# A change to a kernel

A Trainium2 kernel in raw Bass. Each change is traced through the code before it is run; then its result is given, and at the end why.

## The inputs

The reference program's inputs, by name, type and shape:

~~~text
L0_attn_query: float32 [2, 512, 256]
L0_attn_w_q: float32 [256, 2048]
L0_attn_b_q: float32 [2048]
L0_attn_w_k: float32 [256, 2048]
L0_attn_b_k: float32 [2048]
L0_attn_w_v: float32 [256, 2048]
L0_attn_b_v: float32 [2048]
L0_attn_w_o: float32 [2048, 256]
L0_attn_b_o: float32 [256]
L0_ffn_wg_router: float32 [32, 256]
L0_ffn_w_gate: float32 [32, 256, 176]
L0_ffn_w_up: float32 [32, 256, 176]
L0_ffn_w_down: float32 [32, 176, 256]
L0_ffn_ws_gate: float32 [256, 352]
L0_ffn_ws_up: float32 [256, 352]
L0_ffn_ws_down: float32 [352, 256]
L0_c: float32 [2, 256]
L0_wmod: float32 [256, 1536]
L1_attn_Wq: float32 [192, 256]
L1_attn_Wk: float32 [192, 256]
L1_attn_Wv: float32 [384, 256]
L1_attn_Wa: float32 [6, 256]
L1_attn_Wb: float32 [6, 256]
L1_attn_A_log: float32 [6]
L1_attn_dt_bias: float32 [6]
L1_attn_conv_q_w: float32 [192, 1, 4]
L1_attn_conv_k_w: float32 [192, 1, 4]
L1_attn_conv_v_w: float32 [384, 1, 4]
L1_attn_Wg: float32 [384, 256]
L1_attn_norm_w: float32 [64]
L1_attn_Wo: float32 [256, 384]
L1_ffn_gate_w: float32 [32, 256]
L1_ffn_w_gate_up: float32 [32, 256, 352]
L1_ffn_w_down: float32 [32, 176, 256]
L1_ffn_ws_gate_up: float32 [256, 704]
L1_ffn_ws_down: float32 [352, 256]
L1_c: float32 [2, 256]
L1_wmod: float32 [256, 1536]
~~~

## The kernel

This version passes the check below. Parts that the changes do not touch are left out, as marked.

~~~python
from contextlib import ExitStack, contextmanager
import numpy as np
import concourse.bass as bass
import concourse.mybir as mybir
F32 = mybir.dt.float32
BF16 = mybir.dt.bfloat16
F16 = mybir.dt.float16
I32 = mybir.dt.int32
ALU = mybir.AluOpType
ACT = mybir.ActivationFunctionType
X = mybir.AxisListType.X
P = 128
B, T, D = 2, 512, 256
TOK = B * T
NT = TOK // P
TB = T // P
KT = D // P
NMOD = 6 * D
HEADS, HD = 16, 128
SCALE = float(HD) ** -0.5
E, TOPK, F = 32, 6, 176
FH = F // 2
# ... lines 23 to 30 left out
SB = SLOTS // P
DH, DK, DV = 6, 32, 64
QKV = DH * (2 * DK + DV)
CH = 96
NCH = QKV // CH
TAPS = 4
LEVELS = [2, 4, 8, 16, 32, 64]
NEG = -1.0e30
CF = {}
# ... lines 40 to 44 left out
CF_W = _at
# ... lines 46 to 50 left out
CB_W = _at
def constants():
    i = np.arange(P)
    cf = np.zeros((P, CF_W), np.float32)
# ... lines 55 to 66 left out
    cb = np.zeros((P, CB_W), np.float32)
# ... lines 68 to 76 left out
def stage(nc, *names, gathers=0):
    NAMES["stage"] = NAMES.get("stage", 0) + 1
    guards = [nc.semaphore(f"{n}_s{NAMES['stage']}") for n in names]
    sems = [g.__enter__() for g in guards]
    SEMS.append((gathers, guards, sems))
    yield sems
def renew(nc):
    with nc.Block() as block:
        @block.sync
        def _(sp):
            for n, _, sems in SEMS:
                for s in sems[n:]:
                    sp.sem_clear(s)
    for n, guards, _ in reversed(SEMS):
# ... lines 91 to 93 left out
class Steps:
    def __init__(self, engine, sem, base=0):
        self.engine, self.sem, self.base, self.n = engine, sem, base, 0
    def __call__(self, ins):
        ins.then_inc(self.sem, 1)
        self.n += 1
        self.engine.wait_ge(self.sem, self.base + self.n)
NAMES = {}
# ... lines 102 to 170 stand in the diff
        self.nc, self.k, self.layer, self.shift, self.banks = nc, k, layer, shift, banks
        self.moments, self.root, self.shaped, self.scaled, self.hT_full, self.hT_used = sems
        self.st = ctx.enter_context(sbuf(nc, "st", [P, NT, 6], F32))
        self.mv = ctx.enter_context(sbuf(nc, "mv", [P, NT, 2], F32))
        self.rt = ctx.enter_context(sbuf(nc, "rt", [P, NT], F32))
    def vector_moments(self, step, half):
# ... lines 177 to 185 left out
    def scalar_root(self, act, half):
        s = slice(half * TB, (half + 1) * TB)
        act.wait_ge(self.moments, half + 1)
        self.nc.scalar.activation(self.rt[:, s], self.rt[:, s], ACT.Sqrt).then_inc(self.root, 1)
    def vector_scale(self, dve, step, half):
# ... lines 191 to 195 left out
        for t in tiles:
            last = v.tensor_scalar(k.h[:, t], k.x[:, t], self.mv[:, t, 0:1], self.rt[:, t:t + 1],
                                   ALU.subtract, ALU.mult)
            if t % 2:
                step(last)
                for u in (t - 1, t):
                    v.tensor_tensor(k.h[:, u], k.h[:, u], k.mod[:, self.layer, half, (self.shift + 1) * D:
                                                                (self.shift + 2) * D], ALU.mult).then_inc(self.shaped, 1)
    def gpsimd_shift(self, pool, half):
        k = self.k
        for t in range(half * TB, (half + 1) * TB):
            pool.wait_ge(self.shaped, t + 1)
            self.nc.gpsimd.tensor_tensor(k.h[:, t], k.h[:, t], k.mod[:, self.layer, half, self.shift * D:
                                                                     (self.shift + 1) * D], ALU.add
                                         ).then_inc(self.scaled, 1)
    def tensor_transpose(self, pe, half):
        if half:
            pe.wait_ge(self.hT_used, KT)
        for kt in range(KT):
# ... lines 215 to 217 left out
                    pe.wait_ge(self.scaled, t + 1)
                last = self.nc.tensor.transpose(self.k.ps[:, self.banks[kt], q * P:(q + 1) * P],
                                                self.k.h[:, t, kt * P:(kt + 1) * P], self.k.identf)
            last.then_inc(self.hT_full, 1)
    def scalar_evacuate(self, act, half):
        for kt in range(KT):
# ... lines 224 to 254 stand in the diff
    with stage(nc, *names) as sems, ExitStack() as ctx:
        (w0_in, w1_in, bias_in, pj0_full, pj1_full, pj0_used, pj1_used, s_full, max_done, p_done, sums_inv,
         p_scaled, t0_full, t1_full, t0_used, t1_used, o_full, o_used) = sems
        w_in = [w0_in, w1_in]
        pj_full, pj_used = [pj0_full, pj1_full], [pj0_used, pj1_used]
        def sb(name, shape, dt=F32):
            return ctx.enter_context(sbuf(nc, name, shape, dt))
# ... lines 262 to 275 left out
        with nc.Block() as block:
            @block.sync
            def _(sp):
                sp.dma_start(bias[:], k.ins["b_qkv"]).then_inc(bias_in, 16)
                for h in range(2):
                    sp.dma_start(w[:, h], k.ins["w_qkv"][h]).then_inc(w_in[h], 16)
                def load(h, slot):
                    sp.wait_ge(pj_full[1], 3 * (h - 1))
                    sp.dma_start(w[:, slot], k.ins["w_qkv"][bass.ds(h, 1)].rearrange("o p a b c -> (o p) a b c")
                                 ).then_inc(w_in[slot], 16)
# ... lines 286 to 289 left out
            def _(pe):
                pe.wait_ge(bias_in, 16)
                fill = [0, 0]
                def project(h, slot, parts, banks=(0, 1)):
                    if "q" in parts:
                        pe.wait_ge(w_in[slot], 8 * (h - slot) + 16)
# ... lines 296 to 384 left out
            def _(dve):
# ... lines 386 to 391 left out
                def maxima(h, b):
                    u = 2 * h + b
                    for n, tiles in enumerate(s_banks):
                        dve.wait_ge(s_full, 3 * u + n + 1)
                        for q, col in tiles:
                            last = nc.vector.tensor_reduce(nmax[:, b, q:q + 1], k.ps[:, S0 + n, col:col + (q + 1) * P],
                                                           axis=X, op=ALU.max, negate=True)
# ... lines 399 to 429 left out
            def _(pool):
                def scale(h, b):
# ... lines 432 to 440 left out
            def _(act):
# ... lines 442 to 494 left out
class AttentionOut:
    NAMES = ["b_in", "y_full", "y_used"]
    def __init__(self, nc, k, ctx, sems, attn, wo):
        self.nc, self.k, self.attn, self.wo = nc, k, attn, wo
        self.b_in, self.y_full, self.y_used = sems
        self.bo = ctx.enter_context(sbuf(nc, "bo", [P, D], F32))
        self.y = ctx.enter_context(sbuf(nc, "y", [P, 2, D], F32))
# ... lines 502 to 513 left out
    def vector_tile(self, dve, step, t, bank):
        v, k, y = self.nc.vector, self.k, self.y[:, t % 2]
        if t == 0:
            dve.wait_ge(self.b_in, 16)
        dve.wait_ge(self.y_full, t + 1)
        step(v.tensor_tensor(y, k.ps[:, bank, 0:D], self.bo[:], ALU.add))
        dve.sem_inc(self.y_used, 1)
        step(v.tensor_tensor(y, y, k.mod[:, 0, t // TB, 2 * D:3 * D], ALU.mult))
        step(v.tensor_tensor(k.x[:, t], k.x[:, t], y, ALU.add))
# ... lines 523 to 530 left out
class DeltaOut:
    NAMES = ["w_in", "n_in", "sq_done", "sum_done", "root_done", "w_done", "og_done", "t_full", "t_used", "y_full",
             "y_used"]
    NJ = DH * DV // P
    def __init__(self, nc, k, ctx, sems, gate, o_all):
        self.nc, self.k, self.gate, self.o_all = nc, k, gate, o_all
# ... lines 537 to 556 left out
    def vector_before(self, dve, step, half):
# ... lines 558 to 563 left out
        step(v.tensor_reduce(ms, self.sq[:, half * TB:(half + 1) * TB].rearrange("p t (h d) -> p t h d", d=DV),
                             axis=X, op=ALU.add))
# ... lines 566 to 582 left out
    def transpose(self, pe, t):
        pe.wait_ge(self.og_done, t + 1)
        if t >= 2:
            pe.wait_ge(self.t_used, t - 1)
        for j in range(self.NJ):
            last = self.nc.tensor.transpose(self.k.ps[:, 2 + t % 2, j * P:(j + 1) * P],
                                            self.o_all[:, t, j * P:(j + 1) * P], self.k.identf)
        last.then_inc(self.t_full, 1)
# ... lines 591 to 603 left out
    def vector_tile(self, dve, step, t, bank):
        v, k, y = self.nc.vector, self.k, self.y[:, t % 2]
        dve.wait_ge(self.y_full, t + 1)
        step(v.tensor_tensor(y, k.ps[:, bank, 0:D], k.mod[:, 1, t // TB, 2 * D:3 * D], ALU.mult))
        dve.sem_inc(self.y_used, 1)
        step(v.tensor_tensor(k.x[:, t], k.x[:, t], y, ALU.add))
def route_stage(nc, k, n, h_dram, Residual, *residual_buffers):
# ... lines 611 to 616 left out
    with stage(nc, *names) as sems, stage(nc, *Norm.NAMES) as norm_sems, \
# ... lines 618 to 628 left out
        rep = sb("rep", [P, NT, E + 2])
# ... lines 630 to 646 left out
        gate = sb("sgate", [P, 2, T])
# ... lines 648 to 650 left out
        before, ones = k.cb[:, slice(*CB["before"])], k.cb[:, slice(*CB["ones"])]
        LOGITS, TABLE, GUB, YB = 0, 1, 2, 6
        units = [(half, c, at, w) for half in range(2) for c, (at, w) in enumerate(FS_CHUNKS)]
        norm = Norm(nc, k, ctx, norm_sems, n, 3, (LOGITS, TABLE))
        residual = Residual(nc, k, ctx, residual_sems, *residual_buffers)
        with nc.Block() as block:
            @block.sync
            def _(sp):
                residual.sync_loads(sp)
                sp.dma_start(wr[:], k.ins[f"router{n}"]).then_inc(w_in, 16)
                sp.dma_start(wgu[:], k.ins[f"ws_gu{n}"]).then_inc(ws_in, 16)
                for c, (at, w) in enumerate(FS_CHUNKS):
                    sp.dma_start(wd[0:w, c], k.ins[f"ws_down{n}"][at:at + w, :]).then_inc(ws_in, 16)
                sp.wait_ge(norm.scaled, NT)
                sp.dma_start(h_dram.rearrange("(t p) d -> p t d", p=P), k.h[:]).then_inc(h_out, 16)
                sp.wait_ge(h_out, 16)
            @block.tensor
            def _(pe):
# ... lines 669 to 724 left out
            def _(act):
# ... lines 726 to 751 left out
                for t in range(NT):
# ... lines 753 to 755 left out
                    nc.scalar.activation(rhs[:, t % HOTS], hot_a[:, t % HOTS], ACT.Copy,
                                         scale=k.cf[:, CF["token"][0] + t:CF["token"][0] + t + 1]).then_inc(rhs_done, 1)
            @block.gpsimd
            def _(pool):
                residual.gpsimd_before(pool)
                norm.gpsimd_shift(pool, 0)
                norm.gpsimd_shift(pool, 1)
                for m, (half, c, at, w) in enumerate(units):
                    pool.wait_ge(gate_done, m + 1)
                    nc.gpsimd.tensor_tensor(ac[0:w, c, half * T:(half + 1) * T], gate[0:w, m % 2], up[0:w, m % 2],
                                            ALU.mult).then_inc(act_done, 1)
            @block.vector
            def _(dve):
# ... lines 769 to 781 left out
                if n == 1:
                    step(v.tensor_reduce(gx[:, :, 0:GROUPS], lg[:].rearrange("p t (g e) -> p t g e", g=GROUPS),
                                         axis=X, op=ALU.max))
# ... lines 785 to 854 left out
def expert_stage(nc, k, n, h_dram, y_dram):
# ... lines 856 to 859 left out
    XS = min(2, GU)
    WS = 4
    nb = -(-cap // P)
    rows = min(cap, P)
# ... lines 864 to 867 left out
    with stage(nc, *names, gathers=2) as sems, ExitStack() as ctx:
        (x0_in, x1_in, w0_in, w1_in, w2_in, w3_in, ids_done, xT0_full, xT1_full, xT0_used, xT1_used, gu_full,
         gate_done, act_done, y_full, y_done, y0_out, y1_out, zero_done, zero_out, ids_seen) = sems
        w_in, x_in, y_out = [w0_in, w1_in, w2_in, w3_in], [x0_in, x1_in], [y0_out, y1_out]
# ... lines 872 to 876 left out
        ids = sb("ids", [P, XS, SB], I32)
        xe = sb("xe", [P, XS, SB, D])
        xT = sb("xT", [P, XS, KT, SLOTS])
        gate = sb("gate", [FH, 2, cap])
# ... lines 881 to 884 left out
        with nc.Block() as block:
            @block.sync
            def _(sp):
# ... lines 888 to 899 left out
            def _(pool):
                nc.gpsimd.memset(zero[:], 0.0).then_inc(zero_done, 1)
                def gather(g, slot):
                    nc.gpsimd.tensor_copy(ids[:, slot], k.table[:, bass.ds(g * SB, SB)]).then_inc(ids_done, 1)
                    pool.wait_ge(ids_done, g + 1)
                    pool.sem_inc(ids_seen, 1)
                    for s in range(SB):
                        nc.gpsimd.indirect_dma_start(
                            out=xe[:, slot, s], out_offset=None, in_=h_dram,
                            in_offset=bass.IndirectOffsetOnAxis(ap=ids[:, slot, s:s + 1], axis=0),
                        ).then_inc(x_in[slot], 16)
# ... lines 911 to 917 left out
            def _(pe):
                def transpose(turn, j):
                    g, slot = turn * GU + j, j % XS
                    pe.wait_ge(x_in[slot], turn * (16 * SB * GU // XS) + 16 * SB * (j // XS + 1))
                    for kt in range(KT):
                        pe.wait_ge(xT_used[kt], g + 1)
                        for s in range(SB):
                            last = nc.tensor.transpose(k.ps[:, XT + kt, s * P:(s + 1) * P],
                                                       xe[:, slot, s, kt * P:(kt + 1) * P], k.identf)
                        last.then_inc(xT_full[kt], 1)
                def gate_up(turn, i):
                    g, slot, col = turn * GU + i // per, (i // per) % XS, (i % per) * cap
                    pe.wait_ge(w_in[i % WS], turn * (32 * U // WS) + 32 * (i // WS + 1))
# ... lines 931 to 970 left out
            def _(act):
                def output(turn, i):
# ... lines 973 to 977 left out
                    nc.scalar.copy(yf, pf[:, 0:nb * D]).then_inc(y_done, 1)
                    act.wait_ge(y_done, e + 2)
                    act.dma_start(y_dram[bass.ds(e * cap, cap), :].rearrange("(s p) d -> p s d", p=rows),
                                  ye[0:rows, slot]).then_inc(y_out[slot], 16)
                act.wait_ge(zero_done, 1)
                act.dma_start(y_dram[E * cap:E * cap + 1, :], zero[:]).then_inc(zero_out, 16)
                act.sem_inc(xT_used[1], 1)
                act.sem_inc(y_done, 1)
                for s in y_out:
                    act.sem_inc(s, 16)
                def slots_on_chip(turn, j):
                    act.wait_ge(xT_full[1], turn * GU + j + 1)
                    nc.scalar.copy(xT[:, j % XS, 1], k.ps[:, XT + 1, 0:SLOTS]).then_inc(xT_used[1], 1)
                def gate_of(turn, i):
                    act.wait_ge(gu_full, turn * U + i + 1)
                    nc.scalar.activation(gate[:], k.ps[0:FH, GUB:GUB + 2, 0:cap], ACT.Silu).then_inc(gate_done, 1)
                def step(turn, i, last):
                    if per == 1 and not (last and i + 2 >= U):
                        slots_on_chip(turn, i + 2)
                    if per > 1 and i == U - 1 and not last:
                        slots_on_chip(turn, GU)
                    if not (last and i == U - 1):
                        gate_of(turn, i + 1)
                    output(turn, i)
# ... lines 1002 to 1013 left out
            def _(dve):
                dve.sem_inc(xT_used[0], 1)
                dve.sem_inc(act_done, 1)
# ... lines 1017 to 1023 left out
                def step(turn, i, last):
                    if per == 1 and not (last and i + 2 >= U):
                        slots_on_chip(turn, i + 2)
                    if per > 1 and i == U - 1 and not last:
                        slots_on_chip(turn, GU)
                    if not (last and i == U - 1):
                        act_of(turn, i + 1)
                for j in range(XS):
                    slots_on_chip(0, j)
                act_of(0, 0)
                with dve.Fori(0, turns - 1) as turn:
                    for i in range(U):
# ... lines 1036 to 1098 stand in the diff
            return ctx.enter_context(sbuf(nc, name, shape, dt))
        NGAB = DH * DV + 2 * DH
        wq = sb("wq", [P, KT, QKV])
        wg = sb("wg", [P, KT, NGAB])
        cw = sb("cw", [CH, NCH, TAPS])
        al = sb("al", [P, 2, DH])
        cv = sb("cv", [CH, 2, T])
        ab = sb("ab", [P, NT, 2 * DH])
        xa = sb("xa", [P, NT, DH])
        u = sb("u", [P, NT, DH])
        s = sb("s", [P, NT, DH])
        s2 = sb("s2", [P, NT, DH])
        pl = sb("pl", [P, NT, DH])
        sq = sb("sq", [P, NT, 2 * DH * DK])
# ... lines 1113 to 1118 stand in the diff
                sp.dma_start(wg[:], k.ins["w_gab"]).then_inc(w_in, 16)
                sp.dma_start(wq[:], k.ins["w_qkv1"]).then_inc(w_in, 16)
                sp.dma_start(cw[:], k.ins["conv"]).then_inc(v_in, 16)
                sp.dma_start(al[:, 0], k.ins["A_log"].partition_broadcast(P)).then_inc(v_in, 16)
# ... lines 1123 to 1136 stand in the diff
                        last = nc.tensor.matmul(k.ps[0:CH, XB + m % 2, :], wq[:, kt, c * CH:(c + 1) * CH],
                                                k.hT[:, kt, b * T:(b + 1) * T], start=kt == 0, stop=kt == KT - 1)
                    last.then_inc(x_full[m % 2], 1)
                def transpose(m):
                    pe.wait_ge(conv_done, m + 1)
                    if m >= 2:
                        pe.wait_ge(t_used, m - 1)
                    for q in range(TB):
# ... lines 1145 to 1163 stand in the diff
                nc.tensor.matmul(k.ps[:, CUM, 0:n], k.cf[:, slice(*CF["upto"])], gf, start=True, stop=True)
# ... lines 1165 to 1184 stand in the diff
                act.wait_ge(sq_done, 1)
                nc.scalar.activation(ss[:], ss[:], ACT.Sqrt).then_inc(root_done, 1)
                act.wait_ge(cum_full, 1)
                n = NT * DH
                nc.scalar.activation(cum[:].rearrange("p a t h -> p (a t h)"), k.ps[:, CUM, 0:2 * n], ACT.Exp)
                nc.scalar.activation(tot[:].rearrange("p t h -> p (t h)"), k.ps[0:DK, CUM, 2 * n:3 * n],
                                     ACT.Exp).then_inc(cum_done, 1)
            @block.vector
# ... lines 1193 to 1210 stand in the diff
                        if back < TAPS - 1:
                            step(ins)
# ... lines 1213 to 1218 stand in the diff
                step(v.tensor_tensor(s[:], s[:], u[:], ALU.mult))
                step(v.tensor_tensor(s2[:], s[:], s[:], ALU.mult))
                step(v.tensor_scalar(pl[:], s2[:], 1.0 / 17, None, ALU.mult))
                for d in (15, 13, 11, 9, 7, 5, 3):
                    step(v.scalar_tensor_tensor(pl[:], pl[:], 1.0 / d, s2[:], ALU.add, ALU.mult))
                step(v.scalar_tensor_tensor(pl[:], pl[:], 1.0, s[:], ALU.add, ALU.mult))
                step(v.tensor_scalar(xa[:], xa[:], 0.0, None, ALU.max))
                step(v.scalar_tensor_tensor(xa[:], pl[:], 2.0, xa[:], ALU.mult, ALU.add))
                v.scalar_tensor_tensor(g[:], xa[:], -1.0, al[:, 0].unsqueeze(1).broadcast_to([P, NT, DH]),
                                       ALU.mult, ALU.mult).then_inc(g_done, 1)
                dve.wait_ge(t_used, B * NCH)
# ... lines 1230 to 1244 left out
def delta_stage(nc, k, qkv, g, scl, tot, o_all):
# ... lines 1246 to 1254 left out
    with stage(nc, *names) as sems, ExitStack() as ctx:
        per = len(names) // B
        (l_full, l_used, r_full, r_used, prep_done, decay_done, y_done, lev_done, pool_step, s_step, s_zero) = (
            [sems[b * per + i] for b in range(B)] for i in range(per))
# ... lines 1259 to 1288 left out
        with nc.Block() as block:
            @block.gpsimd
            def _(pool):
# ... lines 1292 to 1294 left out
                def prepare(c, b):
# ... lines 1296 to 1308 left out
                    scaled(wr[b][:, :, DV:], k_at, DK, SKBG).then_inc(prep_done[b], 1)
# ... lines 1310 to 1334 left out
            def _(pe):
# ... lines 1336 to 1437 left out
            def _(act):
# ... lines 1439 to 1441 left out
                def right(c, b, i, out, src):
                    act.wait_ge(r_full[b], c * NRF + i + 1)
                    nc.scalar.activation(out, src, ACT.Copy).then_inc(r_used[b], 1)
                for b in range(B):
                    act.sem_inc(l_used[b], 1)
                    act.sem_inc(r_used[b], 1)
# ... lines 1448 to 1467 left out
            def _(dve):
                v = nc.vector
                with dve.Fori(0, TB) as c:
                    for b in range(B):
                        dve.wait_ge(l_used[b], c * NLF + 1)
                        gt = g[:, bass.ds(c + b * TB, 1)].rearrange("p o h -> p (o h)").unsqueeze(2)
                        v.tensor_tensor(gs[b], k.cf[:, slice(*CF["after"])].unsqueeze(1).broadcast_to([P, DH, P]),
                                        gt.broadcast_to([P, DH, P]), ALU.mult).then_inc(decay_done[b], 1)
# ... lines 1476 to 1494 left out
                    for b in range(B):
# ... lines 1496 to 1500 left out
                        v.tensor_tensor(state[b][:], state[b][:],
                                        k.ps[0:DK, bank(b, 1), 0:DH * DV].rearrange("p (h d) -> p h d", d=DV),
                                        ALU.add).then_inc(r_used[b], 1)
class Kernel:
    pass
def build(nc, ins, out):
# ... lines 1507 to 1509 left out
    k.ins = ins
    ctx = ExitStack()
    with ctx:
        def sb(name, shape, dt=F32):
            return ctx.enter_context(sbuf(nc, name, shape, dt))
        k.ps = ctx.enter_context(nc.psum_tensor("ps", [P, 8, 512], F32))
        k.x = sb("x", [P, NT, D])
        k.h = sb("h", [P, NT, D])
        k.hT = sb("hT", [P, KT, TOK])
        k.mod = sb("mod", [P, 2, B, NMOD])
        k.cf = sb("cf", [P, CF_W])
        k.cb = sb("cb", [P, CB_W], BF16)
        k.identf = k.cf[:, slice(*CF["ident"])]
        k.identb = k.cb[:, slice(*CB["ident"])]
        k.future = k.cb[:, slice(*CB["future"])]
        k.sh = sb("sh", [P, NT, D])
        k.slot = sb("slot", [P, NT, TOPK], I32)
        k.wk = sb("wk", [P, NT, TOPK])
        k.table = sb("table", [P, E * CAP[0] // P], I32)
# ... lines 1529 to 1536 stand in the diff
            with nc.Block() as block:
                @block.sync
                def _(sp):
                    sp.dma_start(wo[:], ins["w_o"]).then_inc(k.wo_in, 16)
# ... lines 1541 to 1549 stand in the diff
            gate = buf("gate_act", [P, NT, DH * DV])
            g = buf("g", [P, NT, DH])
            tot = buf("tot", [DK, NT, DH])
# ... lines 1553 to 1563 stand in the diff
    def rows(m, p=P):
        return np.ascontiguousarray(m.reshape(m.shape[0] // p, p, *m.shape[1:]).swapaxes(0, 1))
    o = {}
    o["cf"], o["cb"] = constants()
    o["x"] = rows(g["L0_attn_query"].reshape(TOK, D))
    for n in (0, 1):
        o[f"c{n}"] = rows(g[f"L{n}_c"].T)
        o[f"wmod{n}"] = rows(g[f"L{n}_wmod"])
    qkv = np.stack([g[f"L0_attn_w_{c}"].reshape(KT, P, HEADS, HD) for c in "qkv"])
# ... lines 1573 to 1594 left out
def kernel(**inputs):
# ... lines 1596 to 1599 left out
    ins = {n[3:]: nc.dram_tensor(n, v.shape, mybir.dt.from_np(v.dtype), kind="ExternalInput").ap()
# ... lines 1601 to 1606 left out
~~~

## The check

Each version is built for the chip and then run in the instruction-level simulator with its race detector on. The run must end, and the outputs must be finite and agree with the reference within bounds. A version can fail by a data race, a semaphore race, a deadlock, NaN or inf, wrong values, a read of memory that it has not written, or a refusal by the build. The simulator fills memory that was never written with NaN and refuses most reads of bytes that still belong to an earlier tile.

## Change 1, to the kernel above

~~~diff
--- before.py
+++ after.py
@@ -102,69 +102,50 @@
 def sbuf(nc, name, shape, dt=F32):
     NAMES[name] = NAMES.get(name, -1) + 1
     return nc.sbuf_tensor(f"{name}_{NAMES[name]}" if NAMES[name] else name, shape, dt)
-def load_stage(nc, k):
-    with stage(nc, "const_in", "c_in", "silu_done", "rep_done", "rows_full", "rows_used", "dve_step") as (
-            const_in, c_in, silu_done, rep_done, rows_full, rows_used, dve_step), ExitStack() as ctx:
-        ct = ctx.enter_context(sbuf(nc, "ct", [P, 2, KT, B], F32))
-        cs = ctx.enter_context(sbuf(nc, "cs", [P, 2, KT, B], F32))
-        rep = ctx.enter_context(sbuf(nc, "rep", [P, 2 * KT * B, P], F32))
-        wm = ctx.enter_context(sbuf(nc, "wm", [P, 2, KT, NMOD], F32))
-        sign = ctx.enter_context(sbuf(nc, "sign", [P, 2, B, D], F32))
-        with nc.Block() as block:
-            @block.sync
-            def _(sp):
-                for l in range(2):
-                    sp.dma_start(ct[:, l], k.ins[f"c{l}"]).then_inc(c_in, 16)
-                sp.dma_start(k.cf[:], k.ins["cf"]).then_inc(const_in, 16)
-                sp.dma_start(k.cb[:], k.ins["cb"]).then_inc(const_in, 16)
-                sp.dma_start(k.x[:], k.ins["x"]).then_inc(const_in, 16)
-                sp.wait_ge(const_in, 48)
-            @block.scalar
-            def _(act):
-                for l in range(2):
-                    act.dma_start(wm[:, l], k.ins[f"wmod{l}"]).then_inc(c_in, 16)
-                act.wait_ge(c_in, 64)
-                nc.scalar.activation(cs[:], ct[:], ACT.Silu).then_inc(silu_done, 1)
-            @block.tensor
-            def _(pe):
-                pe.wait_ge(rep_done, 1)
-                pe.wait_ge(c_in, 64)
-                n = 0
-                for l in range(2):
-                    for b in range(B):
-                        for c in range(3):
-                            if n >= 8:
-                                pe.wait_ge(rows_used, n - 7)
-                            for kt in range(KT):
-                                last = nc.tensor.matmul(k.ps[:, n % 8, :], rep[:, (l * KT + kt) * B + b, :],
-                                                        wm[:, l, kt, 512 * c:512 * c + 512],
-                                                        start=kt == 0, stop=kt == KT - 1)
-                            last.then_inc(rows_full, 1)
-                            n += 1
-            @block.vector
-            def _(dve):
-                step = Steps(dve, dve_step)
-                dve.wait_ge(silu_done, 1)
-                nc.vector.tensor_copy(rep[:], cs[:].rearrange("p l k b -> p (l k b)").unsqueeze(2)
-                                      .broadcast_to([P, 2 * KT * B, P])).then_inc(rep_done, 1)
-                n = 0
-                for l in range(2):
-                    for b in range(B):
-                        for c in range(3):
-                            dve.wait_ge(rows_full, n + 1)
-                            nc.vector.tensor_copy(k.mod[:, l, b, 512 * c:512 * c + 512],
-                                                  k.ps[:, n % 8, :]).then_inc(rows_used, 1)
-                            n += 1
-                dve.wait_ge(rows_used, n)
-                m = k.mod[:].rearrange("p l b (s d) -> p (l b) s d", d=D)
-                for s in (1, 4):
-                    step(nc.vector.tensor_scalar_add(m[:, :, s, :], m[:, :, s, :], 1.0))
-                sg = sign[:].rearrange("p l b d -> p (l b) d")
-                for s in (2, 5):
-                    step(nc.vector.tensor_scalar(sg, m[:, :, s, :], 0.0, 2.0, ALU.is_ge, ALU.mult))
-                    step(nc.vector.tensor_scalar_add(sg, sg, -1.0))
-                    step(nc.vector.tensor_tensor(m[:, :, s, :], m[:, :, s, :], sg, ALU.mult))
-                    step(nc.vector.scalar_tensor_tensor(m[:, :, s, :], m[:, :, s, :], 0.25, sg, ALU.max, ALU.mult))
+class Modulation:
+    NAMES = ["c_in", "silu_done", "rep_done", "rows_full", "rows_used"]
+    FILLS = [(b, c) for b in range(B) for c in range(NMOD // 512)]
+    def __init__(self, nc, k, ctx, sems, layer):
+        self.nc, self.k, self.layer = nc, k, layer
+        self.c_in, self.silu_done, self.rep_done, self.rows_full, self.rows_used = sems
+        self.ct = ctx.enter_context(sbuf(nc, "ct", [P, KT, B], F32))
+        self.rep = ctx.enter_context(sbuf(nc, "rep", [P, KT * B, P], F32))
+        self.wm = ctx.enter_context(sbuf(nc, "wm", [P, KT, NMOD], F32))
+        self.sign = ctx.enter_context(sbuf(nc, "sign", [P, B, 2, D], F32))
+    def scalar_loads(self, act):
+        act.dma_start(self.ct[:], self.k.ins[f"c{self.layer}"]).then_inc(self.c_in, 16)
+        act.dma_start(self.wm[:], self.k.ins[f"wmod{self.layer}"]).then_inc(self.c_in, 16)
+    def scalar_silu(self, act):
+        act.wait_ge(self.c_in, 32)
+        self.nc.scalar.activation(self.ct[:], self.ct[:], ACT.Silu).then_inc(self.silu_done, 1)
+    def vector_repeat(self, dve):
+        dve.wait_ge(self.silu_done, 1)
+        self.nc.vector.tensor_copy(self.rep[:], self.ct[:].rearrange("p k b -> p (k b)").unsqueeze(2)
+                                   .broadcast_to([P, KT * B, P])).then_inc(self.rep_done, 1)
+    def tensor_rows(self, pe):
+        pe.wait_ge(self.c_in, 32)
+        pe.wait_ge(self.rep_done, 1)
+        for n, (b, c) in enumerate(self.FILLS):
+            for kt in range(KT):
+                last = self.nc.tensor.matmul(self.k.ps[:, n, :], self.rep[:, kt * B + b, :],
+                                             self.wm[:, kt, 512 * c:512 * c + 512], start=kt == 0, stop=kt == KT - 1)
+            last.then_inc(self.rows_full, 1)
+    def scalar_rows(self, act):
+        for n, (b, c) in enumerate(self.FILLS):
+            act.wait_ge(self.rows_full, n + 1)
+            self.nc.scalar.copy(self.k.mod[:, self.layer, b, 512 * c:512 * c + 512],
+                                self.k.ps[:, n, :]).then_inc(self.rows_used, 1)
+    def vector_scales(self, dve, step):
+        dve.wait_ge(self.rows_used, len(self.FILLS))
+        m = self.k.mod[:, self.layer].rearrange("p b (s d) -> p b s d", d=D)[:, :, 1:5:3]
+        step(self.nc.vector.tensor_scalar_add(m, m, 1.0))
+    def vector_gates(self, step):
+        v, sg = self.nc.vector, self.sign[:]
+        m = self.k.mod[:, self.layer].rearrange("p b (s d) -> p b s d", d=D)[:, :, 2:6:3]
+        step(v.tensor_scalar(sg, m, 0.0, 2.0, ALU.is_ge, ALU.mult))
+        step(v.tensor_scalar_add(sg, sg, -1.0))
+        step(v.tensor_tensor(m, m, sg, ALU.mult))
+        step(v.scalar_tensor_tensor(m, m, 0.25, sg, ALU.max, ALU.mult))
 class Norm:
     NAMES = ["moments", "root", "shaped", "scaled", "hT_full", "hT_used"]
     def __init__(self, nc, k, ctx, sems, layer, shift, banks):
@@ -224,31 +205,47 @@
             act.wait_ge(self.hT_full, half * KT + kt + 1)
             self.nc.scalar.copy(self.k.hT[:, kt, half * T:(half + 1) * T],
                                 self.k.ps[:, self.banks[kt], :]).then_inc(self.hT_used, 1)
-def norm_stage(nc, k, layer, shift):
-    with stage(nc, "dve_step", *Norm.NAMES) as (dve_step, *sems), ExitStack() as ctx:
-        norm = Norm(nc, k, ctx, sems, layer, shift, (0, 1))
+def first_stage(nc, k):
+    with stage(nc, "x_in", "const_in", "dve_step") as (x_in, const_in, dve_step), \
+            stage(nc, *Modulation.NAMES) as mod_sems, stage(nc, *Norm.NAMES) as norm_sems, ExitStack() as ctx:
+        mod = Modulation(nc, k, ctx, mod_sems, 0)
+        norm = Norm(nc, k, ctx, norm_sems, 0, 0, (6, 7))
         with nc.Block() as block:
+            @block.sync
+            def _(sp):
+                sp.dma_start(k.x[:], k.ins["x"]).then_inc(x_in, 16)
+                sp.dma_start(k.cf[:], k.ins["cf"]).then_inc(const_in, 16)
+                sp.dma_start(k.cb[:], k.ins["cb"]).then_inc(const_in, 16)
+            @block.scalar
+            def _(act):
+                mod.scalar_loads(act)
+                mod.scalar_silu(act)
+                for half in range(2):
+                    norm.scalar_root(act, half)
+                mod.scalar_rows(act)
+                for half in range(2):
+                    norm.scalar_evacuate(act, half)
+            @block.tensor
+            def _(pe):
+                mod.tensor_rows(pe)
+                pe.wait_ge(const_in, 32)
+                for half in range(2):
+                    norm.tensor_transpose(pe, half)
             @block.vector
             def _(dve):
                 step = Steps(dve, dve_step)
-                for half in range(2):
-                    norm.vector_moments(step, half)
+                dve.wait_ge(x_in, 16)
+                norm.vector_moments(step, 0)
+                mod.vector_repeat(dve)
+                norm.vector_moments(step, 1)
+                mod.vector_scales(dve, step)
                 for half in range(2):
                     norm.vector_scale(dve, step, half)
+                mod.vector_gates(step)
             @block.gpsimd
             def _(pool):
                 for half in range(2):
                     norm.gpsimd_shift(pool, half)
-            @block.scalar
-            def _(act):
-                for half in range(2):
-                    norm.scalar_root(act, half)
-                for half in range(2):
-                    norm.scalar_evacuate(act, half)
-            @block.tensor
-            def _(pe):
-                for half in range(2):
-                    norm.tensor_transpose(pe, half)
 def attention_stage(nc, k, attn):
     names = ["w0_in", "w1_in", "bias_in", "pj0_full", "pj1_full", "pj0_used", "pj1_used", "s_full", "max_done",
              "p_done", "sums_inv", "p_scaled", "t0_full", "t1_full", "t0_used", "t1_used", "o_full", "o_used"]
@@ -1036,63 +1033,59 @@
                         step(turn, i, False)
                 for i in range(U):
                     step(turns - 1, i, True)
-def combine_stage(nc, k, n, y_dram, out=None):
-    with stage(nc, "g0_in", "g1_in", "ids_done", "ids_seen", "tile_done", "dve_step", "out_done", gathers=2) as (
-            g0_in, g1_in, ids_done, ids_seen, tile_done, dve_step, out_done), ExitStack() as ctx:
-        g_in = [g0_in, g1_in]
-        ids = ctx.enter_context(sbuf(nc, "cids", [P, 2, TOPK], I32))
-        rows = ctx.enter_context(sbuf(nc, "rows", [P, 2, TOPK, D], F32))
-        acc = ctx.enter_context(sbuf(nc, "acc", [P, 2, D], F32))
-        STEPS = TOPK + 1
+class Combine:
+    NAMES = ["g0_in", "g1_in", "g2_in", "g3_in", "tile_done"]
+    BUFS = 4
+    def __init__(self, nc, k, ctx, sems, n, y_dram):
+        self.nc, self.k, self.n, self.y_dram = nc, k, n, y_dram
+        self.g_in, self.tile_done = sems[:self.BUFS], sems[self.BUFS]
+        self.rows = ctx.enter_context(sbuf(nc, "rows", [P, self.BUFS, TOPK, D], F32))
+        self.acc = ctx.enter_context(sbuf(nc, "acc", [P, 2, D], F32))
+    def gpsimd_tile(self, pool, t):
+        if t >= self.BUFS:
+            pool.wait_ge(self.tile_done, t - self.BUFS + 1)
+        for c in range(TOPK):
+            self.nc.gpsimd.indirect_dma_start(
+                out=self.rows[:, t % self.BUFS, c], out_offset=None, in_=self.y_dram,
+                in_offset=bass.IndirectOffsetOnAxis(ap=self.k.slot[:, t, c:c + 1], axis=0),
+            ).then_inc(self.g_in[t % self.BUFS], 16)
+    def vector_tile(self, dve, step, t):
+        v, k, acc = self.nc.vector, self.k, self.acc[:, t % 2]
+        dve.wait_ge(self.g_in[t % self.BUFS], 16 * TOPK * (t // self.BUFS + 1))
+        for c in range(TOPK):
+            step(v.scalar_tensor_tensor(acc, self.rows[:, t % self.BUFS, c], k.wk[:, t, c:c + 1],
+                                        k.sh[:, t] if c == 0 else acc, ALU.mult, ALU.add))
+        step(v.tensor_tensor(acc, acc, k.mod[:, self.n, t // TB, 5 * D:6 * D], ALU.mult))
+        step(v.tensor_tensor(k.x[:, t], k.x[:, t], acc, ALU.add))
+        dve.sem_inc(self.tile_done, 1)
+def last_stage(nc, k, y_dram, out):
+    with stage(nc, *Combine.NAMES, gathers=Combine.BUFS) as sems, stage(nc, "dve_step", "out_done") as (
+            dve_step, out_done), ExitStack() as ctx:
+        combine = Combine(nc, k, ctx, sems, 1, y_dram)
         with nc.Block() as block:
             @block.gpsimd
             def _(pool):
-                def gather(t, slot):
-                    nc.gpsimd.tensor_copy(ids[:, slot], k.slot[:, bass.ds(t, 1)].rearrange("p o c -> p (o c)")
-                                          ).then_inc(ids_done, 1)
-                    pool.wait_ge(ids_done, t + 1)
-                    pool.sem_inc(ids_seen, 1)
-                    for c in range(TOPK):
-                        nc.gpsimd.indirect_dma_start(
-                            out=rows[:, slot, c], out_offset=None, in_=y_dram,
-                            in_offset=bass.IndirectOffsetOnAxis(ap=ids[:, slot, c:c + 1], axis=0),
-                        ).then_inc(g_in[slot], 16)
-                for t in range(2):
-                    gather(t, t)
-                with pool.Fori(1, NT // 2) as turn:
-                    for s in range(2):
-                        pool.wait_ge(tile_done, 2 * turn + s - 1)
-                        gather(2 * turn + s, s)
+                for t in range(NT):
+                    combine.gpsimd_tile(pool, t)
             @block.vector
             def _(dve):
-                v = nc.vector
-                for b in range(B):
-                    with dve.Fori(0, TB // 2) as turn:
-                        for s in range(2):
-                            t = turn * 2 + (b * TB + s)
-                            dve.wait_ge(g_in[s], turn * (16 * TOPK) + 16 * TOPK * (b * TB // 2 + 1))
-                            step = Steps(dve, dve_step, t * STEPS)
-                            x = k.x[:, bass.ds(t, 1)].rearrange("p o d -> p (o d)")
-                            sh = k.sh[:, bass.ds(t, 1)].rearrange("p o d -> p (o d)")
-                            for c in range(TOPK):
-                                step(v.scalar_tensor_tensor(
-                                    acc[:, s], rows[:, s, c], k.wk[:, bass.ds(t, 1), c].rearrange("p o -> p o"),
-                                    sh if c == 0 else acc[:, s], ALU.mult, ALU.add))
-                            step(v.tensor_tensor(acc[:, s], acc[:, s], k.mod[:, n, b, 5 * D:6 * D], ALU.mult))
-                            v.tensor_tensor(x, x, acc[:, s], ALU.add).then_inc(tile_done, 1)
+                step = Steps(dve, dve_step)
+                for t in range(NT):
+                    combine.vector_tile(dve, step, t)
             @block.sync
             def _(sp):
-                if out is not None:
-                    sp.wait_ge(tile_done, NT)
-                    sp.dma_start(out, k.x[:]).then_inc(out_done, 16)
-                    sp.wait_ge(out_done, 16)
+                for t in range(NT):
+                    sp.wait_ge(combine.tile_done, t + 1)
+                    sp.dma_start(out[:, t], k.x[:, t]).then_inc(out_done, 16)
+                sp.wait_ge(out_done, 16 * NT)
 SK, SKB, SQ, SQG, SKBG, SKE, SVB = range(7)
-def delta_project_stage(nc, k, qkv, gate, g, scl, tot):
-    names = ["w_in", "v_in", "ab_full", "x0_full", "x1_full", "x0_used", "x1_used", "conv_done", "t_full", "t_used",
+def delta_project_stage(nc, k, y_dram, qkv, gate, g, scl, tot):
+    names = ["w_in", "v_in", "ab_full", "x0_full", "x1_full", "x0_used", "x1_used", "tap_done", "conv_done", "t_full", "t_used",
              "gate_full", "gate_used", "abs_done", "exp_done", "sig_done", "sq_done", "root_done", "g_done",
              "cum_full", "cum_done", "dve_step"]
-    with stage(nc, *names) as sems, ExitStack() as ctx:
-        (w_in, v_in, ab_full, x0_full, x1_full, x0_used, x1_used, conv_done, t_full, t_used, gate_full, gate_used,
+    with stage(nc, *names) as sems, stage(nc, *Combine.NAMES, gathers=Combine.BUFS) as combine_sems, \
+            stage(nc, *Modulation.NAMES) as mod_sems, stage(nc, *Norm.NAMES) as norm_sems, ExitStack() as ctx:
+        (w_in, v_in, ab_full, x0_full, x1_full, x0_used, x1_used, tap_done, conv_done, t_full, t_used, gate_full, gate_used,
          abs_done, exp_done, sig_done, sq_done, root_done, g_done, cum_full, cum_done, dve_step) = sems
         x_full, x_used = [x0_full, x1_full], [x0_used, x1_used]
         def sb(name, shape, dt=F32):
@@ -1113,6 +1106,9 @@
         ss = sb("ss", [P, NT, 2 * DH])
         cum = sb("cum", [P, 2, NT, DH])
         XB, TBK, GB, AB, CUM = 0, 2, 4, 6, 7
+        combine = Combine(nc, k, ctx, combine_sems, 0, y_dram)
+        mod = Modulation(nc, k, ctx, mod_sems, 1)
+        norm = Norm(nc, k, ctx, norm_sems, 1, 0, (AB, CUM))
         with nc.Block() as block:
             @block.sync
             def _(sp):
@@ -1123,14 +1119,8 @@
                 sp.dma_start(al[:, 1], k.ins["dt_bias"].partition_broadcast(P)).then_inc(v_in, 16)
             @block.tensor
             def _(pe):
-                pe.wait_ge(w_in, 32)
-                for t in range(NT):
-                    for kt in range(KT):
-                        last = nc.tensor.matmul(k.ps[:, AB, t * 2 * DH:(t + 1) * 2 * DH], k.hT[:, kt, t * P:(t + 1) * P],
-                                                wg[:, kt, DH * DV:], start=kt == 0, stop=kt == KT - 1)
-                last.then_inc(ab_full, 1)
                 def project(m):
-                    c, b = divmod(m, B)
+                    b, c = divmod(m, NCH)
                     if m >= 2:
                         pe.wait_ge(x_used[m % 2], m // 2)
                     for kt in range(KT):
@@ -1145,19 +1135,34 @@
                         last = nc.tensor.transpose(k.ps[:, TBK + m % 2, q * CH:(q + 1) * CH], cv[:, m % 2, q * P:(q + 1) * P],
                                                    k.identf[0:CH, 0:CH])
                     last.then_inc(t_full, 1)
-                project(0)
-                for m in range(1, B * NCH):
-                    project(m)
-                    if m % 2:
-                        t = m // 2
-                        if t >= 2:
-                            pe.wait_ge(gate_used, t - 1)
-                        for kt in range(KT):
-                            last = nc.tensor.matmul(k.ps[:, GB + t % 2, 0:DH * DV], k.hT[:, kt, t * P:(t + 1) * P],
-                                                    wg[:, kt, 0:DH * DV], start=kt == 0, stop=kt == KT - 1)
-                        last.then_inc(gate_full, 1)
-                    transpose(m - 1)
-                transpose(B * NCH - 1)
+                def gates(t):
+                    if t >= 2:
+                        pe.wait_ge(gate_used, t - 1)
+                    for kt in range(KT):
+                        last = nc.tensor.matmul(k.ps[:, GB + t % 2, 0:DH * DV], k.hT[:, kt, t * P:(t + 1) * P],
+                                                wg[:, kt, 0:DH * DV], start=kt == 0, stop=kt == KT - 1)
+                    last.then_inc(gate_full, 1)
+                mod.tensor_rows(pe)
+                pe.wait_ge(w_in, 32)
+                for half in range(2):
+                    norm.tensor_transpose(pe, half)
+                    pe.wait_ge(norm.hT_used, KT * (half + 1))
+                    if half == 0:
+                        pe.wait_ge(mod.rows_used, len(mod.FILLS))
+                    if half == 1:
+                        for t in range(NT):
+                            for kt in range(KT):
+                                last = nc.tensor.matmul(k.ps[:, AB, t * 2 * DH:(t + 1) * 2 * DH],
+                                                        k.hT[:, kt, t * P:(t + 1) * P], wg[:, kt, DH * DV:],
+                                                        start=kt == 0, stop=kt == KT - 1)
+                        last.then_inc(ab_full, 1)
+                    for m in range(half * NCH, (half + 1) * NCH):
+                        project(m)
+                        if m % 2:
+                            gates(m // 2)
+                        if m > half * NCH:
+                            transpose(m - 1)
+                    transpose((half + 1) * NCH - 1)
                 pe.wait_ge(g_done, 1)
                 gf = g[:].rearrange("p t h -> p (t h)")
                 n = NT * DH
@@ -1165,20 +1170,49 @@
                 nc.tensor.matmul(k.ps[:, CUM, n:2 * n], k.cf[:, slice(*CF["after"])], gf, start=True, stop=True)
                 nc.tensor.matmul(k.ps[0:DK, CUM, 2 * n:3 * n], k.cf[:, slice(*CF["ones"])], gf,
                                  start=True, stop=True).then_inc(cum_full, 1)
+            @block.gpsimd
+            def _(pool):
+                for t in range(NT):
+                    combine.gpsimd_tile(pool, t)
+                    if t == TB + 1:
+                        norm.gpsimd_shift(pool, 0)
+                norm.gpsimd_shift(pool, 1)
             @block.scalar
             def _(act):
-                for m in range(B * NCH):
-                    c, b = divmod(m, B)
+                def first_tap(m):
+                    b, c = divmod(m, NCH)
+                    act.wait_ge(x_full[m % 2], m // 2 + 1)
+                    if m >= 2:
+                        act.wait_ge(t_full, m - 1)
+                    nc.scalar.activation(cv[:, m % 2], k.ps[0:CH, XB + m % 2, :], ACT.Copy,
+                                         scale=cw[:, c, TAPS - 1:TAPS]).then_inc(tap_done, 1)
+                def convolved(m):
+                    b, c = divmod(m, NCH)
                     act.wait_ge(t_full, m + 1)
                     nc.scalar.activation(qkv[:, b * TB:(b + 1) * TB, c * CH:(c + 1) * CH],
                                          k.ps[:, TBK + m % 2, 0:TB * CH].rearrange("p (t c) -> p t c", c=CH),
                                          ACT.Silu).then_inc(t_used, 1)
-                    if m % 2:
-                        t = m // 2
-                        act.wait_ge(gate_full, t + 1)
-                        nc.scalar.activation(gate[:, t], k.ps[:, GB + t % 2, 0:DH * DV], ACT.Silu).then_inc(gate_used, 1)
+                mod.scalar_loads(act)
+                mod.scalar_silu(act)
+                mod.scalar_rows(act)
+                act.wait_ge(v_in, 48)
+                for half in range(2):
+                    if half == 0:
+                        norm.scalar_root(act, 0)
+                    norm.scalar_evacuate(act, half)
+                    for m in range(half * NCH, (half + 1) * NCH):
+                        if m == NCH - 2:
+                            norm.scalar_root(act, 1)
+                        first_tap(m)
+                        if m % 2:
+                            t = m // 2
+                            act.wait_ge(gate_full, t + 1)
+                            nc.scalar.activation(gate[:, t], k.ps[:, GB + t % 2, 0:DH * DV], ACT.Silu
+                                                 ).then_inc(gate_used, 1)
+                        if m > half * NCH:
+                            convolved(m - 1)
+                    convolved((half + 1) * NCH - 1)
                 act.wait_ge(abs_done, 1)
-                act.wait_ge(v_in, 48)
                 nc.scalar.activation(al[:, 0], al[:, 0], ACT.Exp)
                 nc.scalar.activation(u[:], u[:], ACT.Exp).then_inc(exp_done, 1)
                 nc.scalar.activation(scl[:, :, SVB], ab[:, :, DH:2 * DH], ACT.Sigmoid).then_inc(sig_done, 1)
@@ -1193,18 +1227,10 @@
             def _(dve):
                 step = Steps(dve, dve_step)
                 v = nc.vector
-                dve.wait_ge(v_in, 48)
-                dve.wait_ge(ab_full, 1)
-                step(v.tensor_copy(ab[:], k.ps[:, AB, 0:NT * 2 * DH].rearrange("p (t c) -> p t c", c=2 * DH)))
-                step(v.tensor_tensor(xa[:], ab[:, :, 0:DH], al[:, 1].unsqueeze(1).broadcast_to([P, NT, DH]), ALU.add))
-                v.scalar_tensor_tensor(u[:], xa[:], -1.0, xa[:], ALU.mult, ALU.min).then_inc(abs_done, 1)
-                for m in range(B * NCH):
-                    c, b = divmod(m, B)
-                    dve.wait_ge(x_full[m % 2], m // 2 + 1)
-                    if m >= 2:
-                        dve.wait_ge(t_full, m - 1)
+                def convolve(m):
+                    b, c = divmod(m, NCH)
                     y, x = cv[:, m % 2], k.ps[0:CH, XB + m % 2, :]
-                    step(v.tensor_scalar(y, x, cw[:, c, TAPS - 1:TAPS], None, ALU.mult))
+                    dve.wait_ge(tap_done, m + 1)
                     for back in range(1, TAPS):
                         ins = v.scalar_tensor_tensor(y[:, back:], x[:, 0:T - back], cw[:, c, TAPS - 1 - back:TAPS - back],
                                                      y[:, back:], ALU.mult, ALU.add)
@@ -1213,6 +1239,29 @@
                     ins.then_inc(conv_done, 1)
                     dve.wait_ge(conv_done, m + 1)
                     dve.sem_inc(x_used[m % 2], 1)
+                mod.vector_repeat(dve)
+                for t in range(TB):
+                    combine.vector_tile(dve, step, t)
+                norm.vector_moments(step, 0)
+                mod.vector_scales(dve, step)
+                norm.vector_scale(dve, step, 0)
+                dve.wait_ge(v_in, 48)
+                for t in range(TB, NT):
+                    combine.vector_tile(dve, step, t)
+                    for m in range(2 * (t - TB), 2 * (t - TB) + 2):
+                        if t < NT - 1:
+                            convolve(m)
+                norm.vector_moments(step, 1)
+                norm.vector_scale(dve, step, 1)
+                for m in range(NCH - 2, NCH):
+                    convolve(m)
+                dve.wait_ge(ab_full, 1)
+                step(v.tensor_copy(ab[:], k.ps[:, AB, 0:NT * 2 * DH].rearrange("p (t c) -> p t c", c=2 * DH)))
+                step(v.tensor_tensor(xa[:], ab[:, :, 0:DH], al[:, 1].unsqueeze(1).broadcast_to([P, NT, DH]), ALU.add))
+                v.scalar_tensor_tensor(u[:], xa[:], -1.0, xa[:], ALU.mult, ALU.min).then_inc(abs_done, 1)
+                for m in range(NCH, B * NCH):
+                    convolve(m)
+                mod.vector_gates(step)
                 dve.wait_ge(exp_done, 1)
                 step(v.tensor_scalar_add(s[:], u[:], 2.0))
                 step(v.reciprocal(s[:], s[:]))
@@ -1529,8 +1578,7 @@
         h_dram = nc.dram_tensor("h_rows", [TOK, D], F32).ap()
         y_dram = [nc.dram_tensor(f"y_rows{n}", [E * CAP[n] + 1, D], F32).ap() for n in (0, 1)]
         k.wo_in = ctx.enter_context(nc.semaphore("wo_in"))
-        load_stage(nc, k)
-        norm_stage(nc, k, 0, 0)
+        first_stage(nc, k)
         with ExitStack() as scope:
             attn = scope.enter_context(sbuf(nc, "attn", [P, HEADS * B, T], F32))
             wo = scope.enter_context(sbuf(nc, "wo", [P, HEADS, D], F32))
@@ -1541,9 +1589,7 @@
             attention_stage(nc, k, attn)
             route_stage(nc, k, 0, h_dram, AttentionOut, attn, wo)
         expert_stage(nc, k, 0, h_dram, y_dram[0])
-        combine_stage(nc, k, 0, y_dram[0])
         renew(nc)
-        norm_stage(nc, k, 1, 0)
         with ExitStack() as scope:
             def buf(name, shape):
                 return scope.enter_context(sbuf(nc, name, shape))
@@ -1553,11 +1599,11 @@
             o_all = buf("o_all", [P, NT, DH * DV])
             scl = buf("scl", [P, NT, 7, DH])
             with sbuf(nc, "qkv", [P, NT, QKV]) as qkv:
-                delta_project_stage(nc, k, qkv, gate, g, scl, tot)
+                delta_project_stage(nc, k, y_dram[0], qkv, gate, g, scl, tot)
                 delta_stage(nc, k, qkv, g, scl, tot, o_all)
             route_stage(nc, k, 1, h_dram, DeltaOut, gate, o_all)
         expert_stage(nc, k, 1, h_dram, y_dram[1])
-        combine_stage(nc, k, 1, y_dram[1], out)
+        last_stage(nc, k, y_dram[1], out)
         return k
 def layouts(a):
     g = {name: np.asarray(v) for name, v in a.items()}
~~~

### Trace

1. Hunks, in order.
- `load_stage` becomes the class `Modulation`: one layer, buffers ct, rep, wm, sign, banks 0 to 5, five semaphores.
- `norm_stage` becomes `first_stage`: Modulation layer 0 with Norm in banks 6 and 7.
- `combine_stage` becomes the class `Combine`: four row slots, static `k.slot` indices, g0 to g3, tile_done.
- `last_stage` stores each tile by itself.
- `delta_project_stage` takes in Combine 0, Modulation 1 and Norm 1 (banks AB=6, CUM=7). Its m order becomes `b, c = divmod(m, NCH)`. The first tap moves to ACT under tap_done.
- `build` calls the new stages, and `renew` now precedes the combine of layer 0.

2. Modulation indices. FILLS has 2*3 = 6 entries, so n = 0..5 and banks 0..5, each written once; no reuse wait is needed. `rep[:, kt * B + b, :]` matches the "p k b" flattening. `1:5:3` picks s = 1, 4 and `2:6:3` picks s = 2, 5, the same chunks as before. The view is [P, 2, 2, 256] and sign is [P, 2, 2, 256], so shapes agree. These operands are written with three free dims, but b and s step evenly (1536 = 2*768), so they come to two, [768, 4] and [1, 256]. The gate arithmetic is unchanged.

3. `first_stage` order. ACT: two loads, `wait_ge(self.c_in, 32)`, Silu, root 0, root 1, six row copies, evacuations. DVE: moments 0, repeat (silu_done 1), moments 1, scales (rows_used 6), scale. Does root 1 block the rows while DVE needs them? Moments 1 needs only x and silu_done, both earlier than ACT's root 1, so no cycle. PE needs rep_done, which DVE gives before moments 1. Rows then flow, then `scaled` feeds the transposes.

4. Does every load have a waiter? x: DVE at x_in 16. cf and cb together: PE at const_in 32, the total of both, before identf is used. ct and wm: c_in 32, the total. Pool reads mod s = 0, written by ACT; it waits for `shaped`, which DVE raises after rows_used 6, so the order is transitive.

5. `mod.vector_gates(step)` in the first stage runs beside Pool's shift of half 1. DVE writes s = 2, 5 for both b; Pool reads s = 0. The two interleave in address but no byte is shared. The column sets 512..767 and 1280..1535 of each b never meet 0..255. No race in bytes.

6. Combine slots. Tile 4 reuses slot 0 after `wait_ge(self.tile_done, 1)`; tile 7 reuses slot 3 after 4. DVE waits 16*6*1 = 96 for t = 0..3 and 192 for t = 4..7. The second six gathers on a semaphore start only after DVE consumed the first 96, so no early increments fill a count. `dve.sem_inc(self.tile_done, 1)` runs on the sequencer, but each prior `step` waited for completion, including the last add into k.x. Good also for the store of `k.x[:, t]`, which waits t+1; out_done is waited only at the total 128. The shape of `out` is set in lines left out; the older store matched it to k.x[:], so a 3-D view accepts `[:, t]`.

7. Deadlock in the delta stage, first part. Pool: tiles 0..3, tile 4 (tile_done 1), tile 5 (tile_done 2), shift 0, tiles 6, 7, shift 1. DVE: repeat, tiles 0..3, moments 0, scales (rows_used 6), scale 0. ACT: loads, Silu, rows, v_in 48, root 0, evacuate 0. DVE's tiles 0..3 need only gathers already issued. PE rows need rep_done, DVE's first instruction. scaled 1..4 arrive, PE transposes into 6 and 7, and waits hT_used 2.

8. Middle part. DVE takes tile 4 (issued before shift 0) then convolve 0, 1; tile 5 then 2, 3; tile 6 then 4, 5; tile 7 none. Tile 6's gather follows shift 0, needs tile_done 3, met. For m = 2: PE `project(2)` waits x_used[0] 1, from convolve(0); ACT `first_tap(2)` waits t_full 1; PE `transpose(0)` came after project(1) and gates(0), and needs conv_done 1. All are earlier in their queues. At m = 5: ACT taps, takes gate_full 3, then convolved(4) needs t_full 5, which needs conv_done 5, met by DVE.

9. Is root 1 well placed? ACT reaches it at m = 6, before first_tap(6). DVE reaches moments 1 after tile 7 and convolve(5), which need only first_tap(5). DVE's scale 1 then waits root 2, and ACT is free to give it. Afterwards DVE runs convolve 6, 7, which feed PE transpose(6), transpose(7), then ACT convolved(7), then evacuate 1. DVE waits ab_full; PE reaches it through transposes of half 1 (scaled 8 from Pool, fed by scale 1) and hT_used 4. Nothing in that chain waits for convolve(8). The cycle does not close.

10. Last part. project(8) waits x_used[0] 4: convolves 0, 2, 4, 6. first_tap(8) waits x_full[0] 5 and t_full 7. m = 15: x_used[1] 7, from 1, 3, ..., 13. gates(7) waits gate_used 6. DVE then runs gates of mod and waits exp_done, which ACT gives after convolved(15). The DVE wait t_used 16 equals the sixteen convolutions.

11. Buffer reuse with the tap on ACT. ACT overwrites cv[m%2] after t_full m-1, when transpose(m-2) has read it. DVE touches the same cv and bank only after tap_done m+1. `dve.sem_inc(x_used...)` follows conv_done, so PE's overwrite of bank XB is behind both ACT's and DVE's reads. ACT's scale operand cw has v_in 48.

12. PSUM banks. Modulation's banks 0..5 become XB, TBK and GB only after rows_used 6 on PE. Bank 6 serves transposes, then AB matmuls behind hT_used 4; DVE reads it behind ab_full, and PE does not write it later. After the transposes of both halves, bank 7 is rewritten only after g_done. No two engines meet in a bank. Each accumulation group in AB closes before the next `start`, so the cleared bits do no harm.

13. Data use. hT half 1 is read only in half 1 or by the AB loop, both behind hT_used 4. gates(t) for t = 0..3 read half 0. Combine reads mod layer 0, s = 5, gated in the first stage; layer 1's s = 2, 5 are gated before the route stage. k.x tiles 0..3 are final before moments 0, tiles 4..7 before moments 1.

14. Space and semaphores. The delta stage grows by 24576 + 2048 + 12288 + 4096 + 2048 + 304 = 45360 B. Persistent buffers are near 64 KB, the scope 51 KB, the stage's own 28 KB; the sum, near 188 KB, is well under 208 KiB. Semaphores grow by about ten after renew; the total cannot be formed, since route's names are left out, but the visible ones stay below the 256 on the core, of which some are reserved. Gather semaphores come first in Combine.NAMES, matching `gathers=Combine.BUFS`, so `sems[n:]` skips exactly them.

15. Weighing. No fault was found. The riskiest new access is ACT's write of cv and read of XB in `first_tap`, shared with DVE and PE; `dve.wait_ge(tap_done, m + 1)` and the t_full wait close it. Residual doubt lies in unseen lines of Norm and renew, and in the interleaved gate write of step 5. The forecast is that the version passes.

Verdict before the run: it passes the check (chance of passing: 85 in 100).

### Result

The version passed the check.

## Why change 1 passed

A near version deadlocked:

~~~text
DeadlockException: Deadlock detected!
simulate(): machine quiescent with 27 timeline(s) still parked — deadlock:
  core 0 I-2854: parked on SemWait { wait: SyncWait { sync_type: semaphore, id: 189, ant_name: Some("conv_done_s9"), wait_mode: sem_ge_imm, wait_value: Some(7), wait_reg: None }, receive_overhead_ns: 12 }
  core 0 I-3142: parked on SemWait { wait: SyncWait { sync_type: semaphore, id: 215, ant_name: Some("shaped_s12"), wait_mode: sem_ge_imm, wait_value: Some(5), wait_reg: None }, receive_overhead_ns: 35 }
[cut]
~~~

From that version to this one:

~~~diff
--- before.py
+++ after.py
@@ -1198,7 +1198,10 @@
                 act.wait_ge(v_in, 48)
                 for half in range(2):
-                    norm.scalar_root(act, half)
+                    if half == 0:
+                        norm.scalar_root(act, 0)
                     norm.scalar_evacuate(act, half)
                     for m in range(half * NCH, (half + 1) * NCH):
+                        if m == NCH - 2:
+                            norm.scalar_root(act, 1)
                         first_tap(m)
                         if m % 2:
~~~

The easiest place to break is the order on ACT between `norm.scalar_root(act, 1)` and the convolutions of half 0. DVE runs convolve 0 to 5 between combine tiles, then `norm.vector_moments(step, 1)` and `norm.vector_scale(dve, step, 1)`, and only then convolve 6 and 7. The scale of half 1 needs ACT's second root.

`if m == NCH - 2:` with NCH = 8 puts that root before `first_tap(6)`. Everything ACT has waited for by then, up to `convolved(4)` with t_full 5, needs at most conv_done 5, which DVE supplies before the moments.

The near version issued root 1 at the top of half 1, behind `convolved(6)` and `convolved(7)`. `convolved(6)` needs t_full 7, so PE's `transpose(6)`, so conv_done 7. DVE gives that only after the scale, which needs root 1. The message shows both ends: a wait on `conv_done_s9` for 7 and one on `shaped_s12` for 5, the first shift tile of half 1. ACT's and DVE's own parked waits are cut from the message, so those two links are likely and come from the code.

The deciding rule comes from the code: each engine's waits stand in its program order, and these four queues must not close a cycle.

The trace in hindsight. The forecast was right. Step 9 decided it: it places root 1 at m = 6, before `first_tap(6)`, and shows that moments 1 needs nothing beyond convolve(5). Its stage buffers recount to 45360 B and its semaphore growth after renew to ten. Steps 3 and 9 rest partly on the left-out bodies of `vector_moments` and `vector_scale`, step 6 on the left-out shape of `out`, and step 14 on left-out lines of `renew`. The pass settles, for the simulator, the doubts of step 15 about Norm, renew and the interleaved gate write. On a chip they are not run.

To carry over. When stages are merged into shared engine queues, find for each wait the last item its producer must finish, and check that the producer's engine does not stand behind a result that the waiting engine gives only after that wait; here a root issued after the last convolutions of a half closed the cycle.
